# A change to a kernel

A Trainium2 kernel in raw Bass. Each change is traced through the code before it is run; then its result is given, and at the end why.

## The inputs

From the reference program:

~~~python
kernel_name = 'mk_gnn_resnorm_d4_gnn_r16_1344f4'
~~~

The reference program's inputs, by name, type and shape:

~~~text
x: float32 [3125, 128]
src: int32 [53125]
dst: int32 [53125]
edge_attr_32: float32 [53125, 32]
edge_attr_32_n2: float32 [53125, 32]
edge_type_16: int32 [53125]
edge_type_8: int32 [53125]
L0_gnn_W1: float32 [4, 128, 128]
L0_gnn_b1: float32 [4, 128]
L0_gnn_W2: float32 [4, 128, 128]
L0_gnn_b2: float32 [4, 128]
L1_gnn_W: float32 [8, 128, 128]
L1_gnn_root: float32 [128, 128]
L1_gnn_bias: float32 [128]
L2_gnn_weight: float32 [8, 128, 128]
L2_gnn_comp: float32 [16, 8]
L2_gnn_attn_w1: float32 [320, 128]
L2_gnn_attn_b1: float32 [128]
L2_gnn_attn_w2: float32 [128, 1]
L2_gnn_attn_b2: float32 [1]
L2_gnn_update: float32 [128, 128]
L3_gnn_W: float32 [8, 128, 128]
L3_gnn_bias_term: float32 [8, 128]
L3_gnn_gate_weight: float32 [8, 128, 1]
L3_gnn_gate_bias: float32 [8, 1]
L3_gnn_loop_weight: float32 [128, 128]
~~~

## The kernel

This version passes the check below. Parts that the changes do not touch are left out, as marked.

~~~python
import concourse.bass as bass
from concourse import mybir
from contextlib import ExitStack
F32 = mybir.dt.float32
BF16 = mybir.dt.bfloat16
I32 = mybir.dt.int32
I16 = mybir.dt.int16
ALU = mybir.AluOpType
ACT = mybir.ActivationFunctionType
AXX = mybir.AxisListType.X
P = 128
N = 3125
# ... lines 13 to 15 left out
BLOCKS = -(-N // P)
NP = BLOCKS * P
LASTN = N - (BLOCKS - 1) * P
TILES = -(-E // P)
STEPS = TILES + BLOCKS - 1
TQ, TC = 104, 4
LAYERS = 4
F = 16
SMALL = 13
TW = TC * P
R1, R2, R3, BASES = 8, 16, 8, 8
EPS = 1e-5
G, NB = 6, 3
SPT = G * NB
TURNS = -(-STEPS // SPT)
LASTG, LASTNB = 4, 2
WSTEPS = TURNS * SPT
GROUPS = (TURNS - 1) * NB + LASTNB
WAITS, PLACES, WROW = SPT, SPT + 6, 2 * SPT + 8
SIZES = (4, 4, 4, 5)
PARTS_AT = (0, 4, 8, 12)
TPT = sum(SIZES)
AHEAD_T = 3
RING, RW = AHEAD_T * TPT, D + 16
# ... lines 40 to 45 stand in the diff
FB = 16
NA = -(-N // (2 * FB)) * 2 * FB
FBLOCKS = NA // FB
FG, FNB = 5, 5
FIT = -(-(TILES + FBLOCKS - 1) // (FG * FNB))
FSTEPS = FIT * FG * FNB
FH = -(-FSTEPS // 2)
FW = 2 * FH
AHEAD = FG * FNB
FROW = 32
FCOLS = BLOCKS * FB
PAIRS = FBLOCKS // 2
FSLOTS = 3
TURN = 4 * FSLOTS
COUNT_MAX = 255
COUNT_MASK = 1023
PARTS3 = 3
KB = 512
CH = -(-NA // KB)
QB = 5
NI = BLOCKS // QB
SLOTS = 3
USES = [len(range(s, QB, SLOTS)) for s in range(SLOTS)]
BANKS = 5
assert max(FSTEPS, TILES, PAIRS) <= COUNT_MASK
assert TQ * TC == TILES and NI * QB == BLOCKS and TURNS == BLOCKS and (BLOCKS - 1) * P < NA <= NP
assert (TURNS - 1) * SPT + LASTG * LASTNB == STEPS and (TURNS - 1) * TPT + SIZES[0] + SIZES[1] == TILES
assert 2 * KB + D + 1 <= BANK3 * KB and TURNS % AHEAD_T == 1
FULLQ, ENDQ = E // TW, E % TW
EVENQ = FULLQ // 16 * 16
assert FULLQ == TQ - 1
TAILN = NA - (BLOCKS - 1) * P
HALF = 2 * DE
class At:
    def __init__(self, k, r):
        self.k, self.r = k, r
    def plus(self, d):
        q, r = divmod(self.r + d, 3)
        return At(self.k + q if q else self.k, r)
    def num(self, mul=1, add=0):
        return self.k * (3 * mul) + (self.r * mul + add)
    def third(self, mul, add):
        return self.k * mul + add
    def exists(self):
        return not isinstance(self.k, int) or self.num() >= 0
    def last(self):
        return isinstance(self.k, int) and self.num() == TURNS - 1
def chunk(c):
    return min(KB, NA - c * KB)
def blocks_of(c):
    return -(-chunk(c) // P)
def gnn(nc, x, src, dst, ea1, ea2, et16, et8, g0w1, g0b1, g0w2, g0b2, g1w, g1root, g1bias,
        g2w, g2comp, g2aw1, g2ab1, g2aw2, g2ab2, g2upd, g3w, g3bias, g3gw, g3gb, g3loop, out):
    with ExitStack() as ctx:
# ... lines 100 to 104 left out
        def sem(name):
            return ctx.enter_context(nc.semaphore(name))
# ... lines 107 to 111 left out
        table3 = dram("table3", (NP * R3, D))
# ... lines 113 to 116 left out
        def carve(shape, dt=F32):
# ... lines 118 to 121 left out
            assert used[0] + words <= BLOCKS * NA // 2
# ... lines 123 to 137 left out
        assert R1 * TW <= SLOTS * SW
# ... lines 139 to 152 left out
        hot = carve([P, NB, G, P])
        un = carve([P, BLOCKS, D])
        bwd = big[0:TQ, hot_at:hot_at + R1 * TW].rearrange("q (r e) -> q r e", r=R1)
        assert hot_at + R1 * TW <= used[0]
# ... lines 157 to 167 left out
        tab = carve([P, (R1 + 1) * D + R3])
        tab2 = carve([P, (R2 + 1) * D])
        rows = carve([P, 3, D])
        b3row = carve([P, R3, D])
        gwrow = carve([P, R3, D])
        gbrow = carve([P, R3])
        gcon = carve([P, R3])
# ... lines 175 to 184 left out
        glog = carve([P, R3])
        gate = carve([P, R3])
        xT1 = carve([P, 3, D])
        xo = carve([P, 3, D])
        assert used[0] <= BLOCKS * NA // 2
# ... lines 190 to 207 left out
        edge_i = carve([1, 2, WSTEPS + SPT], I32)
        edge_f = carve([1, 2, WSTEPS + SPT])
# ... lines 210 to 226 left out
        assert 3 * QB * D + TILES <= NP
# ... lines 228 to 238 left out
        assert o0 + R1 * TW // 2 + 4 <= NP + PARTS3 * NP // 2
# ... lines 240 to 246 left out
        assert o3 + FW <= NP + PARTS3 * NP // 2
# ... lines 248 to 259 left out
        walk_i = sb("walk_i", [1, TURNS, WROW], I32)
        gwalk = sb("gwalk", [1, 2, WSTEPS], I16)
        ends_i = sb("ends_i", [1, P], I32)
        peak_row = sb("peak_row", [1, P + 1])
        peak_i = sb("peak_i", [1, 1], I32)
        peak = sb("peak", [P, 2])
        ends_f = sb("ends_f", [P, 1])
        node_io = sb("node_io", [P, P])
        node_rep = sb("node_rep", [P, P * FG // 2])
        node_iof = node_rep[:, :].bitcast(BF16).rearrange("p (n j) -> p n j", j=FG)
        node_iob = sb("node_iob", [P, P], BF16)
        sl_in = node_rep[:, 0:BASES * SL].rearrange("p (b o) -> p b o", b=BASES)
        sl_out, sl_tmp = (node_rep[:, at_:at_ + R2 * SL].rearrange("p (r o) -> p r o", r=R2)
                          for at_ in (BASES * SL, (BASES + R2) * SL))
        compb = sb("compb", [P, R2, BASES])
        tile_io = sb("tile_io", [P, TC])
        part_io = sb("part_io", [P, 1])
        tmax = sb("tmax", [P, 6, TC])
        tmax_i = sb("tmax_i", [P, 3, TC], I32)
        ident = sb("ident", [P, P])
        ones = sb("ones", [P, P])
        zerob = sb("zerob", [P, KB], BF16)
        epst = sb("epst", [P, 1])
# ... lines 283 to 288 stand in the diff
        dst_in = sem("dst_in")
        ids_in = sem("ids_in")
        x_in = sem("x_in")
        tab_in = sem("tab_in")
        small_in = sem("small_in")
        iota_set = sem("iota_set")
        setup_dve = sem("setup_dve")
        sel_ready = sem("sel_ready")
        walk_ps = sem("walk_ps")
        walk_set = sem("walk_set")
        gtable_set = sem("gtable_set")
        table0_set = [sem(f"table0_set{s}") for s in range(3)]
        group_free = sem("group_free")
        gidx_set = sem("gidx_set")
        msgs_in = [[sem(f"msgs_in{u}{c}") for c in range(len(SIZES))] for u in range(AHEAD_T)]
        tiles_in = sem("tiles_in")
        tiles_ps = sem("tiles_ps")
        tiles_set = sem("tiles_set")
        near_pads = sem("near_pads")
        near_in = sem("near_in")
        counting = sem("counting")
        carry_ready = sem("carry_ready")
        carry_ps = sem("carry_ps")
        added_ready = sem("added_ready")
        added_ps = sem("added_ps")
        weights_ready = sem("weights_ready")
        weights_ps = sem("weights_ps")
        weights_set = sem("weights_set")
# ... lines 317 to 322 stand in the diff
        zeroed = sem("zeroed")
        idx0_set = sem("idx0_set")
        idx_set = sem("idx_set")
        diag_set = sem("diag_set")
        splitting = sem("splitting")
        xc_in = [sem(f"xc_in{i}") for i in range(2)]
        joining = sem("joining")
        joined = sem("joined")
        ends_ps = sem("ends_ps")
        ends_set = sem("ends_set")
        peak_ps = sem("peak_ps")
        peak_set = sem("peak_set")
        x3_ready = sem("x3_ready")
        sum_ready = sem("sum_ready")
        xpad_set = sem("xpad_set")
        w_in = sem("w_in")
        wmat_in = sem("wmat_in")
        bias_in = sem("bias_in")
        xt_ps = sem("xt_ps")
        prep_ps = sem("prep_ps")
        prep_ready = sem("prep_ready")
        bs_set = sem("bs_set")
        off_set = sem("off_set")
# ... lines 346 to 351 left out
        ghot_ready = sem("ghot_ready")
# ... lines 353 to 362 left out
        xn_set = sem("xn_set")
        xT_ps = sem("xT_ps")
        xT_set = sem("xT_set")
        prod_full = [sem(f"prod_full{j}") for j in range(5)]
        prod_free = [sem(f"prod_free{j}") for j in range(5)]
# ... lines 368 to 376 left out
        tab_set = sem("tab_set")
# ... lines 378 to 439 left out
        def blocks_seen(ph, b, more=0):
            return b.num(1, (ph - 1) * BLOCKS + more)
# ... lines 442 to 445 left out
        def tiles_from(u, c):
            return u.num(TPT, PARTS_AT[c])
# ... lines 448 to 451 left out
        def _(sp):
# ... lines 453 to 485 left out
            def layers(general):
                for l in range(LAYERS):
                    if general:
# ... lines 489 to 514 left out
            sp.dma_start(tab[:, 0:R1 * D].rearrange("p (r o) -> p r o", r=R1), g1w.rearrange("r d o -> d r o")).then_inc(tab_in, 16)
            sp.dma_start(tab[:, R1 * D:(R1 + 1) * D], g1root).then_inc(tab_in, 16)
            sp.dma_start(rows[:, 0, :], g1bias.partition_broadcast(P)).then_inc(tab_in, 16)
# ... lines 518 to 532 left out
            def edges_from(a, at_, rows_, width):
                return bass.AP(a.tensor, a.offset + at_, [[TW, rows_], [1, width]])
# ... lines 535 to 555 left out
            sp.dma_start(tab[:, 0:R3 * D].rearrange("p (r o) -> p r o", r=R3), g3w.rearrange("r d o -> d r o")).then_inc(tab_in, 16)
            sp.dma_start(tab[:, R3 * D:(R3 + 1) * D], g3loop).then_inc(tab_in, 16)
# ... lines 558 to 566 left out
            def rows_with_features(b):
                hold(sp, xn_set, blocks_seen(1, b, 1))
                sp.dma_start(table0[bass.ds(b.num(P), P), :], xo[:, b.r, :]).then_inc(table0_set[b.r], 16)
                for j in range(4):
                    hold(sp, prod_free[j], blocks_seen(1, b, 1))
                sp.dma_start(rows2[bass.ds(b.num(P), P), :], stage[:, b.r, 0:R2 * D]).then_inc(stage_out[b.r], 16)
            over_blocks(rows_with_features)
            rows3 = table3.rearrange("(n r) w -> n (r w)", n=NP)
            def gated_rows(b):
                hold(sp, rows_set, blocks_seen(1, b, 1))
                sp.dma_start(rows3[bass.ds(b.num(P), P), :], stage[:, b.r, 0:R3 * D]).then_inc(stage_out[b.r], 16)
            over_blocks(gated_rows)
            def results(b):
# ... lines 580 to 582 left out
                else:
                    sp.dma_start(out[bass.ds(b.num(P), P), :], xo[:, b.r, :]).then_inc(out_done[b.r], 16)
# ... lines 585 to 591 left out
        def _(pool):
# ... lines 593 to 604 left out
            nc.gpsimd.iota(edge_i[0:1, 0, :], pattern=[[1, TURNS + 1], [0, SPT]], base=-1, channel_multiplier=0).then_inc(off_set, 1)
            nc.gpsimd.iota(edge_i[0:1, 1, :], pattern=[[1, TURNS + 1], [0, SPT]], base=1, channel_multiplier=0).then_inc(off_set, 1)
            pool.wait_ge(off_set, 2)
            nc.gpsimd.memset(edge_i[0:1, 0, STEPS - LASTG + SPT - G:WSTEPS], BLOCKS - 1).then_inc(off_set, 1)
# ... lines 609 to 612 left out
            nc.gpsimd.tensor_tensor(off_f[:, 0, :], bs_f[0:1, 0:STEPS], edge_f[:, 0, SPT - G:SPT - G + STEPS], ALU.subtract)
# ... lines 614 to 621 left out
            def weights_slice(l, q):
# ... lines 623 to 627 left out
                for b in range(BASES):
                    of_b = sl_in[:, b, :].unsqueeze(1).to_broadcast([P, R2, SL])
                    by = compb[:, :, b].unsqueeze(2).to_broadcast([P, R2, SL])
# ... lines 631 to 637 left out
            def general_gathers(z, idx, table, weight):
                pool.wait_ge(ggroup_free, z * GROUPS + NB)
                def body(t):
                    sizes = groups_of(t)
                    for c, n in enumerate(sizes):
                        ordinal = z * GROUPS + t.num(NB, c)
                        hold(pool, ggroup_free, ordinal + 1)
                        _, tile = nc.values_load_multi_w_load_instructions(
                            walk_i[0:1, bass.ds(t.num(), 1), PLACES + c * sizes[0]:PLACES + c * sizes[0] + n].rearrange("p i w -> p (i w)"),
# ... lines 647 to 657 left out
                        hold(pool, gmsgs_in[c], z * (16 * of_c) + t.num(16 * G, 16 * n))
                        if weight is None:
                            pool.sem_inc(gweighted, 1)
                        else:
                            for j in range(n):
                                last = nc.gpsimd.tensor_tensor(ring[:, c * G + j, 0:D], ring[:, c * G + j, 0:D],
                                                               weight[:, bass.ds(tile[j], 1)].to_broadcast([P, D]), ALU.mult)
                            last.then_inc(gweighted, 1)
                turns(pool, body)
            def gathers(ph, table, between=None):
                def body(u):
                    sizes = SIZES[0:2] if u.last() else SIZES
                    for c, n in enumerate(sizes):
                        at_start = isinstance(u.k, int) and u.num() < AHEAD_T
                        pool.wait_ge(gidx_set, (ph - 1) * CHUNKS + FIRST if at_start else u.num(len(SIZES), (ph - 1) * CHUNKS + c + 1))
# ... lines 673 to 678 left out
                    if between and isinstance(u.k, int) and u.num() == 0:
# ... lines 680 to 697 left out
            def passes(general):
# ... lines 699 to 701 left out
                for ph, table, idx, weight in ((1, table1, idx8, w1), (2, table2, tile16, w2), (3, table3, idx8, None)):
# ... lines 703 to 707 left out
                    if general:
# ... lines 709 to 733 left out
        def _(pe):
# ... lines 735 to 767 left out
            def load_row(t, lo, n, top):
                _, vals = nc.values_load_multi_w_load_instructions(
                    walk_i[0:1, bass.ds(t.num(), 1), lo:lo + n].rearrange("p i w -> p (i w)"), engines=[mybir.EngineType.PE],
# ... lines 771 to 800 left out
            def general_sums(z, nodes_first, degrees):
                def body(t):
                    sizes = groups_of(t)
                    blk = load_row(t, 0, sum(sizes), (BLOCKS - 1) * P)
                    for c, n in enumerate(sizes):
                        ordinal = z * GROUPS + t.num(NB, c)
                        pe.wait_ge(gweighted, ordinal + 1)
                        pe.wait_ge(ghot_ready, ordinal + 1)
                        for j in range(n):
                            at_ = blk[c * sizes[0] + j]
                            a, b = ring[:, c * G + j, 0:D], hot[:, c, j, :]
                            last = nc.tensor.matmul(acc[:, bass.ds(at_, P)], *((b, a) if nodes_first else (a, b)),
                                                    start=False, stop=True, skip_group_check=True)
                            if degrees:
                                last = nc.tensor.matmul(misc[:, bass.ds(at_ // P, 1)], hot[:, c, j, :], ones[:, 0:1],
# ... lines 816 to 938 left out
                            late(l, 4 * c, 4 * c + 4)
                            layer_rows(l, c)
                        late(l, 16, BLOCKS - 1)
                    else:
                        late(l, 0, BLOCKS - 1)
                    block_sums(l, range(4, CH), BLOCKS - 1, False).then_inc(sum_ready, 1)
                for c in range(CH):
                    layer_rows(LAYERS - 1, c)
            def first_products():
                def body(i):
                    def tp(q):
                        pe.wait_ge(xb_ready, seen(i, q) + 1)
                        pe.wait_ge(xTb_ready, seen(i, q) + 1)
                        o = (5 + q % 2) * KB
                        nc.tensor.transpose(acc[:, o:o + P], xb[:, q, :], ident[:, :]).then_inc(tp_full, 1)
                    tp(0)
                    for q in range(QB):
                        if q + 1 < QB:
                            tp(q + 1)
                        pe.wait_ge(xTb_ready, seen(i, q) + 3)
                        for j, (c0, c1) in enumerate(PRODUCTS1):
                            b = bank_of(q, j)
# ... lines 961 to 967 stand in the diff
                    pe.wait_ge(bank_free[b], NI * 3 + 1)
            def clear_bank(b):
                nc.tensor.matmul(acc[:, b * KB:(b + 1) * KB], zerob[:, 0:P], zerob[:, :], start=True, stop=True)
            def transposed(ph, b):
                pe.wait_ge(xn_set, blocks_seen(ph, b, 1))
                after(pe, prod_free[SIDE], blocks_seen(ph, b))
                nc.tensor.transpose(acc[:, BANK3 * KB:BANK3 * KB + P], xo[:, b.r, :], ident[:, :]).then_inc(xT_ps, 1)
            def products(ph, b):
                if ph == 1:
                    side = (SIDE, acc[:, BANK3 * KB + P:BANK3 * KB + 2 * P], tab2[:, R2 * D:(R2 + 1) * D])
                    parts = [(j, psum_bank(4 + j), tab2[:, j * KB:(j + 1) * KB]) for j in range(4)] + [side]
                else:
                    side = (SIDE, acc[:, BANK3 * KB + P:BANK3 * KB + 2 * P + R3], tab[:, R3 * D:(R3 + 1) * D + R3])
                    parts = [side] + [(j, psum_bank(4 + j), tab[:, j * KB:(j + 1) * KB]) for j in range(2)]
                pe.wait_ge(xT_set, blocks_seen(ph, b, 1))
                for j, o, table in parts:
                    after(pe, prod_free[j], blocks_seen(ph, b))
                    nc.tensor.matmul(o, xT1[:, b.r, :], table, start=True, stop=True).then_inc(prod_full[j], 1)
            def sums(ph, t):
                sizes = groups_of(t)
                width = D + 1 if ph == 1 else D
                if ph == 3:
                    blk = load_row(t, 0, sum(sizes), 2 * KB)
                elif t.last():
                    blk = load_row(t, 0, sum(sizes), 2 * KB)
                    upto = load_row(t, WAITS, len(sizes), TILES)
                else:
                    blk = load_row(t, 0, WAITS + len(sizes), max(2 * KB, TILES))
                    upto = blk[WAITS:]
                place = load_row(t, PLACES, sum(sizes), (RING - 1) * RW)
                def landed(u, k):
                    pe.wait_ge(msgs_in[u.r][k], msgs_before(ph, u, k) + 16 * SIZES[k])
                for c, n in enumerate(sizes):
                    if ph < 3:
                        pe.wait_ge(tiles_in, (upto[c] & COUNT_MASK) + (ph - 1) * TILES)
                    elif c == 0:
                        if isinstance(t.k, int) and t.num() == 0:
# ... lines 1005 to 1012 left out
                    pe.wait_ge(hot_ready, t.num(NB, (ph - 1) * GROUPS + c + 1))
                    for j in range(n):
                        s = c * sizes[0] + j
                        last = nc.tensor.matmul(acc[:, bass.ds(blk[s], width)], hot[:, c, j, :], ring_flat[:, bass.ds(place[s], width)],
# ... lines 1017 to 1019 left out
            def one_pass(ph, general):
                def body(t):
                    b = t.plus(-1)
                    made = ph < 3 and b.exists()
                    for c in ([] if general else sums(ph, t)):
                        if c == 1 and made:
                            transposed(ph, b)
                    if general and made:
# ... lines 1028 to 1030 left out
                    if not general and b.exists() and not (isinstance(b.k, int) and b.num() + 3 >= BLOCKS):
                        pe.wait_ge(sum_read, blocks_seen(ph, b, 1))
                        clear_bank(b.r)
                if general:
# ... lines 1035 to 1059 left out
                for c in range(TC):
                    last = nc.tensor.transpose(misc[:, c * TQ:(c + 1) * TQ], total[:, 0, c * P:(c + 1) * P], ident[0:TQ, 0:TQ])
                last.then_inc(weights_ps, 1)
                pe.wait_ge(weights_set, 1)
            def pair_weights():
                pe.wait_ge(prod_free[3], BLOCKS)
                pe.wait_ge(xe_in, 32)
                for n in range(2):
                    last = nc.tensor.transpose(misc[:, n * F:(n + 1) * F], xe[:, n, :], ident[0:F, 0:F])
                last.then_inc(xeT_ps, 1)
                pe.wait_ge(xeT_ready, 1)
                nc.tensor.matmul(misc[0:F, 0:D], xeT[:, 0:F], wattn[:, 0, :], start=True, stop=False)
                nc.tensor.matmul(misc[0:F, 0:D], xeT[:, F:2 * F], wattn[:, 1, :], start=False, stop=False)
                nc.tensor.matmul(misc[0:F, 0:D], feT[:, :], wattn[0:HALF, 2, :], start=False, stop=True).then_inc(h_ps_full, 1)
                pe.wait_ge(alpha_ready, 2)
                nc.tensor.matmul(misc[:, 0:F], alphab[:, :], ident[0:F, 0:F], start=True, stop=True).then_inc(h_ps_full, 1)
            def passes(general):
                hold(pe, un_ready, made(LAYERS, 0))
                first_products()
                edge_weights()
                pe.wait_ge(tab2_in, 32)
                one_pass(1, general)
                for j in (0, 1, 2, 4):
# ... lines 1083 to 1089 stand in the diff
                pe.wait_ge(sum_read, 2 * BLOCKS)
                one_pass(3, general)
            with pe.If(peak_pe > 0):
                general_layers()
                passes(True)
            with pe.Else():
                dense_layers()
                passes(False)
        @block.scalar
        def _(act):
            nc.scalar.preload_act_table(ACT.Copy)
            act.wait_ge(ends_ps, 1)
            nc.scalar.activation(peak_row[:, 0:P], acc[0:1, 5 * KB + 384:5 * KB + 384 + P], ACT.Copy).then_inc(ends_set, 1)
            nc.scalar.activation(ends_i[0:1, :], acc[0:1, 6 * KB + 384:6 * KB + 384 + P], ACT.Copy).then_inc(ends_set, 1)
            act.wait_ge(tiles_ps, 1)
            for t, bank in ((tile8, 3), (tile16, 4)):
                nc.scalar.activation(t[:, :].rearrange("p (q c) -> p c q", c=TC),
                                     acc[:, bank * KB:bank * KB + TILES].rearrange("p (c q) -> p c q", c=TC),
                                     ACT.Copy).then_inc(tiles_set, 1)
            hold(act, ends_set, 2)
            def copy_out(i, r, end):
                hold(act, fstep_done, (end & COUNT_MASK) + AHEAD)
                nc.scalar.activation(adj[:, :, bass.ds(i * (TURN * 2 * FB) + r * 2 * FB, 2 * FB)].rearrange("p h (k n) -> p h k n", k=2),
                                     fslots[r % FSLOTS].rearrange("p k (h n) -> p h k n", n=FB), ACT.Copy).then_inc(flushed, 1)
                hold(act, flushed, i * TURN + (r + 1))
                nc.scalar.activation(fslots[r % FSLOTS], zerob[:, 0:FCOLS].unsqueeze(1).to_broadcast([P, 2, FCOLS]), ACT.Copy).then_inc(zeroed, 1)
# ... lines 1116 to 1131 left out
            for l in range(LAYERS):
                for half, chunks in enumerate((range(0, 4), range(4, CH))):
                    act.wait_ge(sum_ready, l * 2 + (half + 1))
# ... lines 1135 to 1167 left out
            def hand_on(ph, u, c):
                if isinstance(u.k, int) and u.num(len(SIZES), c) >= CHUNKS:
# ... lines 1170 to 1181 left out
            def after_group(ph, t, c):
                act.wait_ge(group_free, t.num(NB, (ph - 1) * GROUPS + c + 1))
# ... lines 1184 to 1186 left out
            def features(ph, b):
                act.wait_ge(xT_ps, blocks_seen(ph, b, 1))
                nc.scalar.activation(xT1[:, b.r, :], acc[:, BANK3 * KB:BANK3 * KB + P], ACT.Copy).then_inc(xT_set, 1)
            def table_parts(b):
                act.wait_ge(stage_out[b.r], slots_used(1, b))
                for j in range(2):
                    act.wait_ge(prod_full[j], blocks_seen(1, b, 1))
                    nc.scalar.activation(stage[:, b.r, j * KB:(j + 1) * KB], psum_bank(4 + j), ACT.Copy).then_inc(prod_free[j], 1)
            def gates(b):
                act.wait_ge(glog_ready, b.num(1, 1))
# ... lines 1197 to 1257 left out
        def _(dve):
# ... lines 1259 to 1272 left out
            for t, w in ((step_io, FW), (node_io, P), (tile_io, TC), (part_io, 1), (col_io, FCOLS)):
                link(nc.vector.tensor_copy(t[:, :], iota_i[:, o:o + w]))
                o += w
            nc.vector.tensor_copy(node_iob[:, :], node_io[:, :])
# ... lines 1277 to 1286 left out
            link(nc.vector.tensor_tensor(tmax[0:TQ, 4:6, :], tmax[0:TQ, 4:6, :],
                                         tmax[0:TQ, 3:4, :].to_broadcast([TQ, 2, TC]), ALU.max))
# ... lines 1289 to 1306 left out
            WHOLE = (TURNS - 1) * SPT
# ... lines 1308 to 1317 left out
            nc.vector.tensor_scalar(walk_i[0:1, :, 0:SPT], turn_f[0:1, 0, :].rearrange("p (i s) -> p i s", i=TURNS), float(KB), None, ALU.mult)
            nc.vector.tensor_scalar(walk_i[0:1, :, PLACES:PLACES + SPT], turn_f[0:1, 1, :].rearrange("p (i s) -> p i s", i=TURNS),
# ... lines 1320 to 1335 left out
            dve.wait_ge(walk_ps, 2)
            link(nc.vector.scalar_tensor_tensor(drel[:, :], bs_f[:, 0:STEPS], -float(P), acc[:, KB:KB + STEPS], ALU.mult, ALU.add))
            dve.wait_ge(walk_ps, 3)
            nc.vector.tensor_copy(fin[:, 0, :].rearrange("p (h s) -> p h s", h=2),
                                  acc[:, 5 * KB:7 * KB].rearrange("p (h s) -> p h s", h=2)[:, :, 0:FH])
            nc.vector.tensor_copy(fin[:, 1, 0:FH], acc[:, 0:FH])
            link(nc.vector.tensor_copy(fin[:, 1, FH:FW], misc[:, 0:FH]))
            nc.vector.engine_nop().then_inc(walk_set, 2)
            nc.vector.tensor_copy(fsrc_i[:, 0, :], fin[:, 1, :])
            link(nc.vector.scalar_tensor_tensor(fdrel[:, :], fbs_f[:, :], -float(FB), fin[:, 0, :], ALU.mult, ALU.add))
            nc.vector.tensor_single_scalar(fsrc_i[:, 1, :], fsrc_i[:, 0, :], 7, ALU.arith_shift_right)
            nc.vector.tensor_scalar(fcount[:, :], fdrel[:, :], 0.0, None, ALU.is_ge)
            link(nc.vector.tensor_single_scalar(fsrc_i[:, 2, :], fsrc_i[:, 0, :], P - 1, ALU.bitwise_and))
            nc.vector.tensor_copy(flow[:, :], fsrc_i[:, 2, :])
            link(nc.vector.scalar_tensor_tensor(fcount[:, :], fdrel[:, :], float(FB), fcount[:, :], ALU.is_lt, ALU.mult))
            link(nc.vector.tensor_copy(fhi[:, :], fsrc_i[:, 1, :]))
            link(nc.vector.scalar_tensor_tensor(fkey[:, :], fhi[:, :], float(FB), fdrel[:, :], ALU.mult, ALU.add))
            link(nc.vector.scalar_tensor_tensor(fkey[:, :], fkey[:, :], 1.0, fcount[:, :], ALU.add, ALU.mult))
            link(nc.vector.tensor_scalar(fkey[:, :], fkey[:, :], -1.0, None, ALU.add))
            link(nc.vector.tensor_copy(later_f[:, :], later_i[:, :]))
            link(nc.vector.tensor_tensor(later_f[:, :], later_f[:, :], ids_f[:, 0, :], ALU.is_equal))
            link(nc.vector.tensor_reduce(peak[0:TQ, 0:1], later_f[:, :], AXX, ALU.max))
            dve.wait_ge(off_set, 6)
# ... lines 1359 to 1367 stand in the diff
            with dve.Fori(0, FIT) as k:
                for q in range(FNB):
                    dve.wait_ge(fstep_done, k * AHEAD + (q + 1) * FG)
                    nc.vector.tensor_tensor(flo[:, q, :, :], node_iof[:, :, :],
                                            flow[:, bass.ds(k * (FG * FNB) + q * FG, FG)].unsqueeze(1).to_broadcast([P, P, FG]),
                                            ALU.is_equal)
                    for j in range(FG):
                        last = nc.vector.tensor_scalar(foh[:, q, j, :], col_io, fkey[:, bass.ds(k * (FG * FNB) + q * FG + j, 1)], None,
                                                       ALU.is_equal)
                    last.then_inc(foh_ready, 1)
            dve.wait_ge(ends_set, 1)
            link(nc.vector.tensor_reduce(peak[0:1, 1:2], peak_row[:, :], AXX, ALU.max))
            nc.vector.tensor_copy(peak_i[0:1, 0:1], peak[0:1, 1:2]).then_inc(peak_set, 1)
            dve.wait_ge(fstep_done, FSTEPS + AHEAD)
            dve.wait_ge(flushed, PAIRS)
            flat = adj[:, :, :].rearrange("p h n -> p (h n)")
            w = (BLOCKS - 1) * (NA + P)
            nc.vector.tensor_tensor(flat[:, 0:w].rearrange("p (b k) -> p b k", b=BLOCKS - 1)[:, :, 0:P],
                                    flat[:, 0:w].rearrange("p (b k) -> p b k", b=BLOCKS - 1)[:, :, 0:P],
                                    ident[:, :].unsqueeze(1).to_broadcast([P, BLOCKS - 1, P]), ALU.add)
            nc.vector.tensor_tensor(flat[:, w:w + TAILN], flat[:, w:w + TAILN], ident[:, 0:TAILN], ALU.add).then_inc(diag_set, 1)
            def rows_of(c):
                return P if c < CH - 1 else TAILN
            def split_chunk(l, c, u):
                nb, n_ = blocks_of(c), rows_of(c)
                p0, p1, p2 = (x3[0:n_, s, 4 * c:4 * c + nb, :] for s in range(PARTS3))
                rem = split[0:n_, 0:nb * D].rearrange("p (b f) -> p b f", f=D)
                def then(ins, n):
                    ins.then_inc(splitting, 1)
                    hold(dve, splitting, made(l, c) * 4 + n)
                then(nc.vector.tensor_copy(p0, u), 1)
                then(nc.vector.tensor_tensor(rem, u, p0, ALU.subtract), 2)
                if l < 0:
                    nc.vector.engine_nop().then_inc(un_ready, 1)
                then(nc.vector.tensor_copy(p1, rem), 3)
                then(nc.vector.tensor_tensor(p2, rem, p1, ALU.subtract), 4)
                nc.vector.engine_nop().then_inc(x3_ready, nb)
            for s in range(PARTS3):
                nc.vector.memset(x3[TAILN:P, s, BLOCKS - 1, :], 0.0)
            for c in range(CH):
                dve.wait_ge(un_ps, c + 1)
                split_chunk(-1, c, acc[0:rows_of(c), 6 * KB:6 * KB + blocks_of(c) * D].rearrange("p (b f) -> p b f", f=D))
                if c == CH - 3:
                    nc.vector.memset(unc[:, 0, 0, :], 0.0).then_inc(xpad_set, 1)
            hold(dve, peak_set, 1)
            peak_dve = load_peak(mybir.EngineType.DVE)
            def general_hots(z):
                dve.wait_ge(ggroup_free, z * GROUPS + NB)
                def body(t):
# ... lines 1417 to 1423 stand in the diff
                nc.vector.tensor_copy(w2T, misc[:, 0:D])
                dve.wait_ge(bias_in, 32)
                nc.vector.tensor_scalar(b2b, ones[:, :], b2c[:, l:l + 1], None, ALU.mult).then_inc(prep_ready, 1)
                dve.wait_ge(prep_ps, 2 * l + 2)
                nc.vector.tensor_copy(l0c[:, 0:2 * D], misc[:, D:3 * D]).then_inc(prep_ready, 1)
                dve.wait_ge(prep_ready, 2 * l + 2)
            def updates(l):
                last = l == LAYERS - 1
                if last:
                    dve.wait_ge(wmat_in, 48)
                for c in range(CH):
                    nb, n_ = blocks_of(c), rows_of(c)
                    dve.wait_ge(un_ps, made(l, c + 1))
                    if last and c == CH - 1:
                        nc.vector.memset(un[TAILN:P, BLOCKS - 1, :], 0.0)
                    o = un[0:n_, 4 * c:4 * c + nb, :] if last else unc[0:n_, 0, 0:nb, :]
                    own = last_bank(c) if last else misc
                    nc.vector.tensor_tensor(o, own[0:n_, 0:nb * D].rearrange("p (b f) -> p b f", f=D),
                                            wrow[0:n_, :].unsqueeze(1).to_broadcast([n_, nb, D]), ALU.add).then_inc(un_ready, 1)
                    if not last:
                        hold(dve, un_ready, made(l, c + 1))
                        split_chunk(l, c, o)
            def join_parts(l):
# ... lines 1447 to 1453 left out
            def layers(general):
                for l in range(LAYERS):
                    if l < LAYERS - 1:
                        merge(l)
                    if general:
# ... lines 1459 to 1464 left out
            def norm(i, stage_):
# ... lines 1466 to 1481 left out
                else:
                    after(dve, xn_ready, seen(i) if not (isinstance(i, int) and i == 0) else 0)
                    after(dve, tp_full, seen(i) if not (isinstance(i, int) and i == 0) else 0)
                    hold(dve, chain, i * CPI + 3)
                    for q in range(QB):
                        nc.vector.tensor_scalar(xb[:, q, :], yb[:, q, :], bag[:, q, 0:1], rstd[:, q:q + 1],
                                                ALU.subtract, ALU.mult).then_inc(xb_ready, 1)
                    hold(dve, xb_ready, seen(i) + QB)
                    nc.vector.engine_nop().then_inc(chain, 1)
            def first_nodes():
                def body(i, ahead):
                    for q in range(QB):
                        if ahead:
                            norm(i + 1, q)
                        s = q % SLOTS
                        bk = [acc[:, bank_of(q, j) * KB:(bank_of(q, j) + 1) * KB] for j in range(3)]
                        def full(j):
                            dve.wait_ge(bank_full[bank_of(q, j)], bank_use(i, q, j) + 1)
                        def freed(ins, j):
                            ins.then_inc(bank_free[bank_of(q, j)], 1)
                        b1 = bass.ds(i * QB + q, 1)
                        after(dve, stage_out[s], slot_use(i, q) * 16)
                        full(1)
                        freed(nc.vector.tensor_copy(stage[:, s, KB:2 * KB], bk[1]), 1)
                        full(2)
# ... lines 1507 to 1512 stand in the diff
                before = t.plus(-1)
                if before.exists():
# ... lines 1515 to 1521 stand in the diff
                link_at = b.num(CPB, CPI * NI + (ph - 1) * BLOCKS * CPB)
                dve.wait_ge(chain, link_at)
                after(dve, xn_set, blocks_seen(ph, b))
                if general:
                    own = flat(un)
                else:
                    c = 1 if t is None else 0
                    at_ = At(BLOCKS // 3, 0) if t is None else t
                    dve.wait_ge(group_free, at_.num(NB, (ph - 1) * GROUPS + c + 1))
                    own = acc[:, b.r * KB:b.r * KB + D]
                    if ph == 1:
                        nc.vector.tensor_copy(indeg[:, bass.ds(b.num(), 1)], acc[:, b.r * KB + D:b.r * KB + D + 1])
                nc.vector.tensor_tensor(y1[:, :], own, flat(rest), ALU.add).then_inc(sum_read, 1)
                hold(dve, sum_read, blocks_seen(ph, b, 1))
                nc.vector.scalar_tensor_tensor(y1[:, :], y1[:, :], 0.0, flat(xn), ALU.max, ALU.add).then_inc(chain, 1)
                hold(dve, chain, link_at + 1)
                nc.vector.bn_stats(bst1[:, :], y1[:, :]).then_inc(chain, 1)
                hold(dve, chain, link_at + 2)
                nc.vector.bn_aggr(bag1[:, :], bst1[:, :]).then_inc(bag1_ready, 1)
            def block_norm(ph, b):
                link_at = b.num(CPB, CPI * NI + (ph - 1) * BLOCKS * CPB)
                dve.wait_ge(std1_ready, blocks_seen(ph, b, 1))
# ... lines 1544 to 1550 left out
                nc.vector.tensor_scalar(xn[:, bass.ds(b.num(), 1), :].rearrange("p b f -> p (b f)"), y1[:, :], bag1[:, 0:1], rstd1[:, 0:1],
                                        ALU.subtract, ALU.mult).then_inc(chain, 1)
            def table_parts(ph, b):
                own = rest[:, bass.ds(b.num(), 1), :].rearrange("p b f -> p (b f)")
                if ph == 1:
                    dve.wait_ge(stage_out[b.r], slots_used(1, b))
                    for j in (2, 3):
                        dve.wait_ge(prod_full[j], blocks_seen(1, b, 1))
                        nc.vector.tensor_copy(stage[:, b.r, j * KB:(j + 1) * KB], psum_bank(4 + j)).then_inc(prod_free[j], 1)
                    dve.wait_ge(prod_full[SIDE], blocks_seen(1, b, 1))
                    nc.vector.tensor_scalar(own, acc[:, BANK3 * KB + P:BANK3 * KB + 2 * P], indeg[:, bass.ds(b.num(), 1)], None,
                                            ALU.mult).then_inc(prod_free[SIDE], 1)
                else:
                    dve.wait_ge(prod_full[SIDE], blocks_seen(2, b, 1))
                    nc.vector.tensor_tensor(glog[:, :], acc[:, BANK3 * KB + 2 * P:BANK3 * KB + 2 * P + R3], gcon[:, :], ALU.add
                                            ).then_inc(glog_ready, 1)
                    nc.vector.tensor_copy(own, acc[:, BANK3 * KB + P:BANK3 * KB + 2 * P]).then_inc(prod_free[SIDE], 1)
                    dve.wait_ge(stage_out[b.r], slots_used(2, b))
                    for j in range(2):
                        dve.wait_ge(prod_full[j], blocks_seen(2, b, 1))
                        nc.vector.tensor_tensor(stage[:, b.r, j * KB:(j + 1) * KB], psum_bank(4 + j),
                                                b3row[:, :, :].rearrange("p r o -> p (r o)")[:, j * KB:(j + 1) * KB], ALU.add
                                                ).then_inc(prod_free[j], 1)
                    dve.wait_ge(gate_ready, b.num(1, 1))
                    for j in range(2):
                        hold(dve, prod_free[j], blocks_seen(2, b, 1))
                        half = stage[:, b.r, j * KB:(j + 1) * KB].rearrange("p (r w) -> p r w", w=D)
                        last = nc.vector.tensor_tensor(half, half, gate[:, j * R3 // 2:(j + 1) * R3 // 2].unsqueeze(2).to_broadcast([P, R3 // 2, D]),
                                                       ALU.mult)
                    last.then_inc(rows_set, 1)
            def one_pass(ph, general):
                def body(t):
                    b, before = t.plus(-1), t.plus(-2)
                    if not general:
# ... lines 1585 to 1588 left out
                    if b.exists():
                        block_sum(ph, t, b, general)
                    if not general and not t.last():
# ... lines 1592 to 1594 left out
                if general:
# ... lines 1596 to 1608 left out
                block_sum(ph, None, last, general)
# ... lines 1610 to 1618 left out
            def edge_weights():
# ... lines 1620 to 1637 left out
                for z in range(2):
                    nc.vector.tensor_tensor(carry[:, 2 * z * R1:(2 * z + 1) * R1], edge_k[:, 1 - z:2 - z].to_broadcast([TQ, R1]),
                                            edge_k[:, 2:3].to_broadcast([TQ, R1]), ALU.mult)
# ... lines 1641 to 1670 left out
            def gate_constants():
                dve.wait_ge(tab_in, 5 * 16)
                gtmp = un[:, 0:R3, :]
                counted(nc.vector.tensor_tensor(gtmp, tab[:, 0:R3 * D].rearrange("p (r o) -> p r o", r=R3), gwrow[:, :, :], ALU.mult))
                counted(nc.vector.tensor_reduce(tab[:, (R3 + 1) * D:(R3 + 1) * D + R3], gtmp, AXX, ALU.add))
# ... lines 1676 to 1678 left out
                nc.vector.engine_nop().then_inc(tab_set, 1)
            def pair_weights():
                counted(nc.vector.tensor_single_scalar(w1[:, :].bitcast(I32), tile16[:, :], R2 - 1, ALU.bitwise_and))
                counted(nc.vector.tensor_copy(rel16[:, :], w1[:, :].bitcast(I32)))
                dve.wait_ge(h_ps_full, 1)
                counted(nc.vector.tensor_tensor(hsum[:, :], misc[0:F, 0:D], rows[0:F, 1, :], ALU.add))
                nc.vector.scalar_tensor_tensor(hdot[:, :], hsum[:, :], 0.0, rows[0:F, 2, :], ALU.max, ALU.mult,
                                               accum_out=logit[:, :]).then_inc(logit_ready, 1)
                dve.wait_ge(alpha_ready, 1)
                nc.vector.tensor_scalar(alphab[:, :], ones[0:F, :], alpha[:, :], None, ALU.mult).then_inc(alpha_ready, 1)
                dve.wait_ge(h_ps_full, 2)
                counted(nc.vector.tensor_copy(alphar[:, :], misc[:, 0:F]))
                for r in range(R2):
                    if r == 0:
                        counted(nc.vector.tensor_scalar(w2[:, :], rel16[:, :], float(r), alphar[:, r:r + 1], ALU.is_equal, ALU.mult))
                    else:
                        counted(nc.vector.tensor_scalar(w1[:, :], rel16[:, :], float(r), alphar[:, r:r + 1], ALU.is_equal, ALU.mult))
                        counted(nc.vector.tensor_tensor(w2[:, :], w2[:, :], w1[:, :], ALU.add))
                nc.vector.engine_nop().then_inc(weights_set, 1)
            def passes(general):
                dve.wait_ge(un_ready, made(LAYERS, 0))
                nc.vector.tensor_copy(idx8[:, :], tile8[:, :]).then_inc(idx_set, 1)
                nc.vector.memset(ring[:, :, D:D + 1], 1.0)
# ... lines 1702 to 1714 stand in the diff
                one_pass(3, general)
            with dve.If(peak_dve > 0):
                nc.vector.tensor_copy(idx0[:, :], tile8[:, :]).then_inc(counting, 1)
                dve.wait_ge(counting, 1)
                nc.vector.tensor_single_scalar(idx0[:, :], idx0[:, :], 3, ALU.arith_shift_right).then_inc(idx0_set, 1)
                nc.vector.tensor_scalar(walk_i[0:1, :, 0:SPT], gwalk[0:1, 0, :].rearrange("p (i s) -> p i s", i=TURNS), float(P), None, ALU.mult)
                nc.vector.tensor_copy(walk_i[0:1, :, PLACES:PLACES + SPT], gwalk[0:1, 1, :].rearrange("p (i s) -> p i s", i=TURNS)
                                      ).then_inc(walk_general, 1)
                layers(True)
                n_count[0] = 1
                passes(True)
            with dve.Else():
                layers(False)
                n_count[0] = 0
                passes(False)
_INS = ['x', 'src', 'dst', 'edge_attr_32', 'edge_attr_32_n2', 'edge_type_16', 'edge_type_8',
        'L0_gnn_W1', 'L0_gnn_b1', 'L0_gnn_W2', 'L0_gnn_b2', 'L1_gnn_W', 'L1_gnn_root', 'L1_gnn_bias',
        'L2_gnn_weight', 'L2_gnn_comp', 'L2_gnn_attn_w1', 'L2_gnn_attn_b1', 'L2_gnn_attn_w2', 'L2_gnn_attn_b2',
        'L2_gnn_update', 'L3_gnn_W', 'L3_gnn_bias_term', 'L3_gnn_gate_weight', 'L3_gnn_gate_bias', 'L3_gnn_loop_weight']
_OUTS = [((N, D), 'float32')]
def kernel(**inputs):
    import numpy as _np
# ... lines 1737 to 1751 left out
~~~

## The check

Each version is built for the chip and then run in the instruction-level simulator with its race detector on. The run must end, and the outputs must be finite and agree with the reference within bounds. A version can fail by a data race, a semaphore race, a deadlock, NaN or inf, wrong values, a read of memory that it has not written, or a refusal by the build. The simulator fills memory that was never written with NaN and refuses most reads of bytes that still belong to an earlier tile.

## Change 1, to the kernel above

~~~diff
--- before.py
+++ after.py
@@ -40,6 +40,7 @@
 CHUNKS = (TURNS - 1) * len(SIZES) + 2
 FIRST = AHEAD_T * len(SIZES)
 BANK3 = 3
+NODES_BANK = 6
 SL = 8
 SLICES = D // SL
 SLOPS = 2 * BASES - 1
@@ -283,6 +284,7 @@
         indeg = sb("indeg", [P, BLOCKS])
         acc = ps("acc", [P, 7 * KB])
         misc = ps("misc", [P, KB])
+        node_ps = acc[:, NODES_BANK * KB:NODES_BANK * KB + P]
         fslots = [acc[:, i * 2 * KB:(i + 1) * 2 * KB].rearrange("p (k c) -> p k c", k=2)[:, :, 0:FCOLS]
                   for i in range(FSLOTS)]
         pads_set = sem("pads_set")
@@ -317,6 +319,7 @@
         indeg_clear = sem("indeg_clear")
         ends_ready = sem("ends_ready")
         hot_ready = sem("hot_ready")
+        nodes_set = sem("nodes_set")
         foh_ready = sem("foh_ready")
         fstep_done = sem("fstep_done")
         flushed = sem("flushed")
@@ -961,7 +964,7 @@
                             pe.wait_ge(bank_free[b], bank_use(i, q, j) + 1)
                             nc.tensor.matmul(acc[:, b * KB:b * KB + c1 - c0], xTb[:, q, :], tab[:, c0:c1],
                                              start=True, stop=True).then_inc(bank_full[b], 1)
-                pe.wait_ge(tab_set, 1)
+                pe.wait_ge(tab_in, 48)
                 nodes(pe, body)
                 pe.wait_ge(xTb_ready, BLOCKS + 2)
                 for b in range(BANKS):
@@ -1083,7 +1086,7 @@
                     pe.wait_ge(prod_free[j], BLOCKS)
                 pe.wait_ge(sum_read, BLOCKS)
                 pair_weights()
-                pe.wait_ge(tab_set, 2)
+                pe.wait_ge(tab_set, 1)
                 one_pass(2, general)
                 for j in (0, 1, 4):
                     pe.wait_ge(prod_free[j], 2 * BLOCKS)
@@ -1359,9 +1362,9 @@
             dve.wait_ge(gwalk_set, 1)
             nc.vector.tensor_reduce(peak_row[0:1, P:P + 1], off_f[:, 0, :], AXX, ALU.max)
             nc.vector.engine_nop().then_inc(ends_ready, 1)
-            def one_hot(o, s, n):
+            def one_hot(o, numbers, s, n):
                 return nc.vector.tensor_tensor(
-                    o, node_iob[:, :].unsqueeze(1).to_broadcast([P, n, P]),
+                    o, numbers.unsqueeze(1).to_broadcast([P, n, P]),
                     drel[:, bass.ds(s, n)].unsqueeze(2).to_broadcast([P, n, P]), ALU.is_equal)
             link(nc.vector.tensor_copy(node_iof[:, :, :], node_io[:, :].unsqueeze(2).to_broadcast([P, P, FG])))
             dve.wait_ge(tiles_set, 2)
@@ -1417,7 +1420,7 @@
                     sizes = groups_of(t)
                     for c, n in enumerate(sizes):
                         dve.wait_ge(ggroup_free, z * GROUPS + t.num(NB, c + 1))
-                        one_hot(hot[:, c, 0:n, :], t.num(SPT, c * sizes[0]), n).then_inc(ghot_ready, 1)
+                        one_hot(hot[:, c, 0:n, :], node_iob[:, :], t.num(SPT, c * sizes[0]), n).then_inc(ghot_ready, 1)
                 turns(dve, body)
             def merge(l):
                 dve.wait_ge(prep_ps, 2 * l + 1)
@@ -1507,6 +1510,7 @@
                         freed(nc.vector.tensor_tensor(rest[:, b1, :].rearrange("p b f -> p (b f)"), bk[2][:, 0:D], rows[:, 0, :], ALU.add), 2)
                 for n_ in range(NORMS):
                     norm(0, n_)
+                dve.wait_ge(tab_in, 48)
                 nodes_ahead(dve, body)
             def hot_group(ph, t, c):
                 sizes = groups_of(t)
@@ -1515,7 +1519,12 @@
                     dve.wait_ge(group_free, before.num(NB, (ph - 1) * GROUPS + c + 1))
                 else:
                     after(dve, group_free, (ph - 1) * GROUPS)
-                one_hot(hot[:, c, 0:sizes[c], :], t.num(SPT, c * sizes[0]), sizes[c]).then_inc(hot_ready, 1)
+                at_, half = t.num(SPT, c * sizes[0]), sizes[c] // 2
+                if ph == 1:
+                    one_hot(hot[:, c, 0:half, :], node_iob[:, :], at_, half)
+                    one_hot(hot[:, c, half:2 * half, :], node_iob[:, :], t.num(SPT, c * sizes[0] + half), half).then_inc(hot_ready, 1)
+                else:
+                    one_hot(hot[:, c, 0:sizes[c], :], node_ps, at_, sizes[c]).then_inc(hot_ready, 1)
             def block_sum(ph, t, b, general):
                 def flat(a):
                     return a[:, bass.ds(b.num(), 1), :].rearrange("p b f -> p (b f)")
@@ -1702,13 +1711,15 @@
                 nc.vector.memset(near_i[:, :], -1)
                 nc.vector.memset(kinds_i[:, :], 0).then_inc(near_pads, 1)
                 dve.wait_ge(x_in, 32)
-                dve.wait_ge(tab_in, 48)
-                nc.vector.engine_nop().then_inc(tab_set, 1)
                 first_nodes()
                 dve.wait_ge(small_in, SMALL * 16)
                 dve.wait_ge(xn_ready, BLOCKS)
                 edge_weights()
                 one_pass(1, general)
+                if not general:
+                    dve.wait_ge(prod_free[2], BLOCKS)
+                    nc.vector.tensor_copy(node_ps, node_io[:, :]).then_inc(nodes_set, 1)
+                    dve.wait_ge(nodes_set, 1)
                 gate_constants()
                 pair_weights()
                 one_pass(2, general)
~~~

### Trace

1. The diff, in order.
 - `NODES_BANK = 6` is a constant, and `node_ps` is `acc` columns 3072 to 3199: [128,128] fp32, 512 of the 2048 bytes of PSUM bank 6.
 - `nodes_set` is one new semaphore.
 - `first_products` waits `tab_in` 48 in place of `tab_set` 1.
 - PE waits `tab_set` 1 in place of 2 before `one_pass(2, general)`.
 - `one_hot` gains a `numbers` operand, and `general_hots` passes `node_iob`.
 - The DVE wait on `tab_in` 48 moves from ahead of `first_nodes()` to just ahead of `nodes_ahead`.
 - `hot_group` makes two half-groups in phase 1 and reads `node_ps` in phases 2 and 3.
 - DVE `passes` loses the `tab_in` wait and the `tab_set` nop. When not general it gains a wait on `prod_free[2]`, a copy into `node_ps`, and a wait on `nodes_set`.

2. Who else touches bank 6? Phase 1 products use `psum_bank(4 + j)` for j = 0..3. `acc` has seven banks and `misc` is separate, so j = 2 is bank 6. In `first_products` the transposes use `(5 + q % 2) * KB`, banks 5 and 6. Phase 2 products use `range(2)`, banks 4 and 5, with the side product in bank 3. Node sums go to `bass.ds(blk[s], width)` with a bound of 2*KB, and `2 * KB + D + 1 <= BANK3 * KB` keeps them in banks 0 to 2. `clear_bank(b.r)` is also banks 0 to 2. `pair_weights` writes only `misc`. The printed lines of phases 2 and 3 leave bank 6 alone.

3. Is PE finished with bank 6 when DVE writes it? Phase 1 `table_parts` waits `prod_full[2]`, copies bank 6 and increments `prod_free[2]`, once per block. PE's own `for j in (0, 1, 2, 4): pe.wait_ge(prod_free[j], BLOCKS)` confirms that the total is 25. DVE's `dve.wait_ge(prod_free[2], BLOCKS)` therefore means that the 25th product was made and its copy completed. It waits on increments from earlier in its own queue, so it cannot block. The next product with j = 2 does not exist in later phases, so 25 is also the final value.

4. Is the copy legal, and is it seen? The source `node_io` is SBUF and written in setup; the printed aliases over iota storage (`node_iof`, `sl_in`, `sl_out`) sit on `node_rep`, not on `node_io`. The output is fp32, a 4-byte dtype, which PSUM takes from a VectorE write. The copy increments `nodes_set` and DVE waits for 1 before going on, which covers the same-engine read-after-write that the Trainium skill's VectorE page says the automatic per-op DRAIN does not make safe.

5. Is the later read legal? `one_hot(..., node_ps, ...)` takes in0 from PSUM and in1 from `drel`, which is SBUF. The Trainium skill's PSUM page allows a VectorE instruction one tensor input from PSUM, and this has exactly one. The output `hot` comes from `carve` with F32 as default, in SBUF. The middle dim of size n has step 0 on the input, as it had with `node_iob`. Values 0 to 127 are exact in both dtypes, so the comparison yields the same ones and zeros.

6. Bank conflicts during these reads: PE writes banks 0 to 5. ACT reads bank 3 in `features`; its printed `table_parts` reads banks 4 and 5. None is bank 6, which is what the collision rule counts.

7. Might a phase 2 hot be made before the copy? Lines 1596 to 1608 are left out. The body's `if not general and not t.last():` after `block_sum` fits the first group of the next turn, since the last turn has none after it. Printed calls give no phase 2 group ahead of `one_pass(2, general)`, and the omitted lines are not guessed at.

8. Split in phase 1. Turn 0 has sizes 6, 6, 6: half is 3, slots 0..2 from step c*6 and slots 3..5 from c*6+3. Turn 12 is the same, with offset 12*18. The last turn has sizes 4, 4: half is 2, steps 0..1 and 2..3 of each group. All are even, so no column is left stale. `group_free` is waited for before the first half. Only the second half increments `hot_ready`, so the count is still one per group. Does it vouch for the first half? VectorE is strict FIFO by the skill's account, with an in-order pipe, and the two write disjoint slots; the increment on the second instruction follows both.

9. `tab_in`. The first three DMAs (`g1w`, `g1root`, `g1bias`) give 48, so PE's wait needs all three in full. Might a fourth DMA supply a part? It overwrites `tab`, which PE reads only after this wait. SP's hold before it stands in omitted lines; it has to follow PE's reads, and those follow PE's wait. DVE's moved wait precedes its first `freed`, and without DVE's releases PE cannot finish the nodes, so it too comes earlier.

10. Did PE rely on the removed nop for DVE's earlier work? PE holds `un_ready` first. Its transposes wait `xb_ready` and its products `xTb_ready` and `bank_free`. The ones written by `memset(ring[:, :, D:D + 1], 1.0)` are read in phase 1 after `hot_ready`, a later DVE increment. Nothing printed is left uncovered.

11. The moved DVE wait. `norm(0, n_)` now runs without it. Its printed part reads `yb`, `bag` and `rstd`; `x_in` 32 is still waited for. The first read of `rows[:, 0, :]` is in `body`, behind the moved wait. `norm` lines 1466 to 1481 are left out.

12. `tab_set` totals. The only printed increment left is in `gate_constants`, so the count reaches 1. PE waits 1 after its `pair_weights`, which matches the old second increment. DVE's `gate_constants` waits on `tab_in` 80 and not on PE's phase 2, so no cycle arises. Both general and dense branches run it. No other printed waiter exists.

13. In the general branch `node_ps` is not written and `hot_group`'s reader is not printed as called; `general_hots` uses `node_iob`. PSUM grows by nothing, since `node_ps` is a view. One semaphore is added; the total cannot be formed from the printed lines.

14. No fault was found. The riskiest new access is the copy into bank 6, closed by `dve.wait_ge(prod_free[2], BLOCKS)` before it and `dve.wait_ge(nodes_set, 1)` after it. The forecast is a pass, with remaining doubt in omitted waits on `tab_set` and `tab_in`.

Verdict before the run: it passes the check (chance of passing: 84 in 100).

### Result

The version passed the check. It also gave the right result on a Trainium2 chip.

## Why change 1 passed

A near version failed with a data race:

~~~text
PsumBankConflict: PSUM bank conflict (core 0): PE WRITE(acc) and the earlier DVE READ(acc) both use PSUM bank 3, partitions 0-31, and nothing orders them: the earlier instruction is DVE instruction #1262 and engine PE is only synchronized with DVE instructions through #1260.
Prior Instruction I-45431 : DVE TensorTensor wait:S[group_free]>=5 out=[dt.float32@adj_set+21748:[[39200, 128], [1, 768]]] in=[dt.float32@acc_set+1920:[[3584, 128], [0, 6], [1, 128]], dt.bfloat16@drel_set+42:[[440, 128], [1, 6], [0, 128]]] op=AluOpType.is_equal  update:S[hot_ready]++1
[cut]
~~~

From that version to this one (the hunks that bear on the fault; 4 others are left out):

~~~diff
--- before.py
+++ after.py
@@ -41,5 +41,5 @@
 FIRST = AHEAD_T * len(SIZES)
 BANK3 = 3
-NODES_AT = 384
+NODES_BANK = 6
 SL = 8
 SLICES = D // SL
@@ -286,5 +285,5 @@
         acc = ps("acc", [P, 7 * KB])
         misc = ps("misc", [P, KB])
-        node_ps = acc[:, BANK3 * KB + NODES_AT:BANK3 * KB + NODES_AT + P]
+        node_ps = acc[:, NODES_BANK * KB:NODES_BANK * KB + P]
         fslots = [acc[:, i * 2 * KB:(i + 1) * 2 * KB].rearrange("p (k c) -> p k c", k=2)[:, :, 0:FCOLS]
                   for i in range(FSLOTS)]
@@ -1520,5 +1520,10 @@
                 else:
                     after(dve, group_free, (ph - 1) * GROUPS)
-                one_hot(hot[:, c, 0:sizes[c], :], node_ps, t.num(SPT, c * sizes[0]), sizes[c]).then_inc(hot_ready, 1)
+                at_, half = t.num(SPT, c * sizes[0]), sizes[c] // 2
+                if ph == 1:
+                    one_hot(hot[:, c, 0:half, :], node_iob[:, :], at_, half)
+                    one_hot(hot[:, c, half:2 * half, :], node_iob[:, :], t.num(SPT, c * sizes[0] + half), half).then_inc(hot_ready, 1)
+                else:
+                    one_hot(hot[:, c, 0:sizes[c], :], node_ps, at_, sizes[c]).then_inc(hot_ready, 1)
             def block_sum(ph, t, b, general):
                 def flat(a):
@@ -1707,14 +1712,13 @@
                 nc.vector.memset(kinds_i[:, :], 0).then_inc(near_pads, 1)
                 dve.wait_ge(x_in, 32)
-                dve.wait_ge(tab_in, 48)
-                nc.vector.engine_nop().then_inc(tab_set, 1)
                 first_nodes()
                 dve.wait_ge(small_in, SMALL * 16)
                 dve.wait_ge(xn_ready, BLOCKS)
                 edge_weights()
+                one_pass(1, general)
                 if not general:
+                    dve.wait_ge(prod_free[2], BLOCKS)
                     nc.vector.tensor_copy(node_ps, node_io[:, :]).then_inc(nodes_set, 1)
                     dve.wait_ge(nodes_set, 1)
-                one_pass(1, general)
                 gate_constants()
                 pair_weights()
~~~

The easiest place to break is a PSUM bank that DVE reads as a constant while PE keeps writing it. In the near version `node_ps` was in bank 3. The DVE read at `acc_set+1920` is 3·512+384, bank 3. Its `drel_set+42` (2·18+6) and `group_free` 5 place it at turn 2, group 1 of phase 1. PE writes bank 3 in `transposed` and in the side product; the message does not name which, likely one of these. Those write columns 0 to 263, disjoint from 384 to 511, but the PSUM page's rule is by bank × quadrant, not by address. PE knew DVE only through #1260, and the reader was #1262.

Here `NODES_BANK = 6` moves the constant. PE does write bank 6 in phase 1, through `psum_bank(4 + j)` with j = 2. Hence phase 1 compares with `node_iob` in SBUF, and the copy comes after `one_pass(1, general)` behind `dve.wait_ge(prod_free[2], BLOCKS)`. All 25 products were then made and drained. Phase 2 products use `range(2)`, banks 4 and 5, plus bank 3; sums stay in banks 0 to 2. `nodes_set` orders the copy before DVE's own reads.

The trace in hindsight. The forecast was right. Steps 2, 3 and 6 decided it: in the dense branch the printed users of bank 6 end with the phase 1 products, and the wait for 25 covers the last one. Step 2 is too wide: it overlooked `general_sums`, whose `acc[:, bass.ds(at_, P)]` with bound `(BLOCKS - 1) * P` reaches columns 3072 to 3199, bank 6. That does no harm, because `node_ps` is written only under `if not general`, as step 13 says. Recounted against the code: columns 3072 to 3199, BLOCKS 25, halves 3 and 2, `tab_in` 48 and 80, `tab_set` 1. The message's operand `[0, 6]` also bears out step 5's stepless middle dim. Steps 7, 9, 11 and 12 leaned partly on left-out lines: phase 2 groups ahead of the copy, SP's hold before the fourth `tab` load, the rest of `norm`, other `tab_set` waiters. The pass found no fault from these in the run checked. The general branch of step 13 is not shown as run.

To carry over. When a constant is moved into PSUM for repeated VectorE reads, list every engine's accesses to that whole bank over the phases in which it is read, disjoint columns included, and find the wait that ends the earlier use before the constant is written.
